# Graph network node features through mean, Möbius, SchNet and final passes

A Trainium2 kernel in raw Bass, and a series of changes to it. Each change is traced through the code, then its result is given.

The kernel runs a chain of passes over edges and nodes; each gathers or loads rows into rotating SBUF slots, computes on some of TensorE, ScalarE, VectorE and GpSimd, and scatters or stores the result to tables in HBM. `pipeline(blocks, slots, eng, stages)` unrolls an engine's stages with a delay, so at pipeline step s a stage of delay d handles step s - d, in slot (s - d) mod `slots`. Semaphores between engines count finished steps from an offset of `CREDIT` = 8: `done(t)` is t + 9, and `freed(t, k)` equals `done(t - k)`, which guards the reuse of a slot. Within one engine, `Steps` counts instructions on a private semaphore: `do` only increments it, `settle(but)` waits for all but the last `but` of them, and `step` does both in full.

## The inputs

The reference program's inputs, by name, type and shape:

~~~text
x: float32 [100000, 128]
src: int32 [50000]
dst: int32 [50000]
edge_attr_20: float32 [50000, 20]
edge_weight: float32 [50000]
L0_gnn_W_self0: float32 [128, 128]
L0_gnn_b_self0: float32 [128]
L0_gnn_W_neigh0: float32 [128, 128]
L0_gnn_W_self1: float32 [128, 128]
L0_gnn_b_self1: float32 [128]
L0_gnn_W_neigh1: float32 [128, 128]
L2_gnn_W_in2f: float32 [128, 128]
L2_gnn_b_in2f: float32 [128]
L2_gnn_W_f1: float32 [128, 20]
L2_gnn_b_f1: float32 [128]
L2_gnn_W_f2: float32 [128, 128]
L2_gnn_b_f2: float32 [128]
L2_gnn_W_o1: float32 [128, 128]
L2_gnn_b_o1: float32 [128]
L2_gnn_W_o2: float32 [128, 128]
L2_gnn_b_o2: float32 [128]
L3_gnn_W: float32 [256, 128]
L3_gnn_b: float32 [128]
~~~

## The kernel

This version passes the check below. Parts that the changes do not touch are left out, as marked.

~~~python
from contextlib import ExitStack
import concourse.bass as bass
from concourse import mybir
P = 128
D = 128
N = 100000
E = 50000
G = 4
S = 7
LANES = P * G
C = S * -(-E // (LANES * S))
MAIN = C // S
TAIL_MAX = E // S + 1
FIELDS = 5
SRC, OUT, CONT, RDEG, DST = range(FIELDS)
PARTS = ((SRC, OUT + 1), (CONT, RDEG + 1), (DST, DST + 1))
E_PAD = LANES * C + C + S * (TAIL_MAX + 1)
NB = 4
BN = P * NB
BATCHES = -(-N // BN)
NP = BATCHES * BN
SN = 4
WITH = BATCHES // C
assert WITH * C == BATCHES
JG = 4
GE = P * JG
JH = JG // 2
HE = P * JH
SG = 4
GROUPS = SG * -(-E // (GE * SG))
RBF = 20
DUMMY = NP
AGG_ROWS = NP + GE + 1
EPS_LN = 1e-5
EPS = 1e-7
ONE_MINUS_SQ = float.fromhex("0x1.fffff8p-1")
F32 = mybir.dt.float32
I32 = mybir.dt.int32
ALU = mybir.AluOpType
ACT = mybir.ActivationFunctionType
AX = mybir.AxisListType.X
RED = bass.bass_isa.ReduceOp
CREDIT = 8
def done(t):
    return t + 1 + CREDIT
def freed(t, k):
    return t + 1 + CREDIT - k
def pipeline(blocks, slots, eng, stages, main=None):
    depth = max(stage[0] for stage in stages)
    every = [stage for stage in stages if len(stage) == 2]
    peel = max(1, -(-depth // slots))
    for s in range(peel * slots):
        for d, f, *_ in stages:
            if s >= d:
                f((s - d) // slots, (s - d) % slots)
    def loop(first, last, stages):
        with eng.Fori(first, last) as b:
            for u in range(slots):
                for d, f, *_ in stages:
                    back = (u - d) // slots
                    f(b + back if back else b, (u - d) % slots)
    if main is not None:
        loop(peel, main, stages)
    loop(peel if main is None else main, blocks, every)
    for s in range(depth):
        for d, f in every:
            if s < d:
                back = (s - d) // slots
                f(blocks + back if back else blocks, (s - d) % slots)
def held(eng, sem, value, hold):
    eng.wait_ge(sem, value)
    eng.sem_inc(hold, 1)
class Steps:
    def __init__(self, eng, sem):
        self.eng, self.sem, self.n = eng, sem, 0
    def do(self, ins):
        ins.then_inc(self.sem, 1)
        self.n += 1
    def settle(self, but=0):
        if self.n > but:
            self.eng.wait_ge(self.sem, self.n - but)
    def step(self, ins):
        self.do(ins)
        self.settle()
    def restart(self):
        if self.n:
            self.settle()
# ... lines 88 to 93 left out
def flat(t):
    return t[:].rearrange("p r d -> p (r d)")
def blocks_of(eng, tail):
    return eng.value_load(tail[0:1, 0:1], min_val=1, max_val=TAIL_MAX + 1) + MAIN
ZC = 2048
def clear_table(eng, table, zeros, cleared):
    line = table.rearrange("n d -> (n d)")
    total, at, count = table.shape[0] * table.shape[1], 0, 0
    while at < total:
        n = min(P * ZC, total - at)
        n -= n % P if n > P else 0
        eng.dma_start(line[at:at + n].rearrange("(p c) -> p c", p=P), zeros[:, 0:n // P]).then_inc(cleared, 16)
        at += n
        count += 1
    return count
def gnn_kernel(nc, a, out):
    x = a["x"]
    with ExitStack() as whole:
        def keep(name, shape, dt=F32):
            return whole.enter_context(nc.sbuf_tensor(name, shape, dt))
        meta = [nc.dram_tensor(f"meta{lo}", [S * (MAIN + TAIL_MAX + 1), P, (hi - lo) * G], I32, kind="Internal").ap()
                for lo, hi in PARTS]
        t_mean, t_part, t_z, x1, x2, x3 = (
            nc.dram_tensor(n, [NP, D], F32, kind="Internal").ap() for n in ("t_mean", "t_part", "t_z", "x1", "x2", "x3"))
        t_agg = nc.dram_tensor("t_agg", [AGG_ROWS, D], F32, kind="Internal").ap()
# ... lines 119 to 135 left out
def prepare(nc, a, meta, zeros, t_mean, ident, consts, tail, w, w_f1, col, biases):
    with ExitStack() as ctx:
# ... lines 138 to 140 left out
        def sb(name, shape, dt=F32):
            return ctx.enter_context(nc.sbuf_tensor(name, shape, dt))
        def sem(name):
            sems.append(nc.alloc_semaphore("pre_" + name))
            return sems[-1]
# ... lines 146 to 153 left out
        W = sb("W", [P, G, C + 2])
        NS = sb("NS", [P, G, C + 1])
        SM = sb("SM", [P, G, C + 1])
# ... lines 157 to 172 left out
        ps = [ctx.enter_context(nc.psum_tensor(f"pre_ps{k}", [P, 512], F32)) for k in range(4)]
# ... lines 174 to 229 left out
        def _(act):
            act.preload_act_table_set("natural_log_exp_and_others")
            act.wait_ge(s_zero, 1)
            count = clear_table(act, t_mean, zeros, s_zeroed)
            act.wait_ge(s_zeroed, 16 * count)
        @block.gpsimd
        def _(pool):
            pool.memset(ident[:], 0.0).then_inc(s_pool, 1)
            held(pool, s_pool, 1, s_hold)
            pool.affine_select(out=ident[:], in_=ident[:], compare_op=ALU.not_equal, fill=1.0, base=0,
                               pattern=[[-1, P]], channel_multiplier=1).then_inc(s_pool, 1)
            held(pool, s_lead, 1, s_hold)
            pool.partition_all_reduce(allr[:, 0:1], lead[:, 0:1], P, RED.max).then_inc(s_red, 1)
            pool.partition_all_reduce(allr[:, 1:2], lead[:, 1:2], P, RED.add).then_inc(s_red, 1)
        @block.tensor
        def _(pe):
            pe.wait_ge(s_w, 16 * 22)
            pe.matmul(ps[0][:, 0:D], raw["s0"][:], raw["s1t"][:], start=True, stop=True).then_inc(s_prod, 1)
            pe.matmul(ps[1][:, 0:D], raw["n0"][:], raw["s1t"][:], start=True, stop=False)
            pe.matmul(ps[1][:, 0:D], raw["s0"][:], raw["n1t"][:], start=False, stop=True).then_inc(s_prod, 1)
            pe.matmul(ps[2][:, 0:D], raw["n0"][:], raw["n1t"][:], start=True, stop=True).then_inc(s_prod, 1)
            pe.wait_ge(s_wide, 1)
            pe.matmul(ps[3][:, 0:D], bwide[:], raw["s1t"][:], start=True, stop=True).then_inc(s_prod, 1)
            pe.matmul(ps[3][:, D:2 * D], bwide[:], raw["n1t"][:], start=True, stop=True).then_inc(s_prod, 1)
# ... lines 254 to 343 left out
def mean_pass(nc, meta, tail, source, table, zeros, tables):
    with ExitStack() as ctx:
# ... lines 346 to 348 left out
        def sb(n, shape, dt=F32):
            return ctx.enter_context(nc.sbuf_tensor("mean_" + n, shape, dt))
        def sem(n):
            sems.append(nc.alloc_semaphore("mean_" + n))
            return sems[-1]
# ... lines 354 to 360 left out
        def _(sp):
            n = blocks_of(sp, tail)
            pipeline(n, S, sp, [(0, lambda b, u: load_meta(sp, mt, meta, b, u, scattered, meta_in, s_hold))])
            for u in range(S):
                held(sp, scattered[u], n * (16 * G), s_hold)
        @block.gpsimd
        def _(pool):
            def gather(b, u):
                held(pool, meta_in[u], b * 48 + 48, s_hold)
                gather_rows(pool, source, mt[u], SRC, msg[u], gathered[u])
            def scatter(b, u):
                held(pool, s_row, done(b * S + u), s_hold)
                scatter_rows(pool, table, mt[u], row[u], scattered[u])
            pipeline(blocks_of(pool, tail), S, pool, [(0, gather), (3, scatter)])
        @block.vector
        def _(dve):
            n = blocks_of(dve, tail)
            dve.memset(run[S - 1][:], 0.0).then_inc(s_sum, CREDIT)
            with dve.Fori(0, n) as b:
                for u in range(S):
                    dve.wait_ge(gathered[u], b * (16 * G) + 16 * G)
                    dve.wait_ge(s_row, freed(b * S + u, S))
                    dve.wait_ge(s_sum, done(b * S + u - 1))
                    for g in range(G):
                        ins = dve.scalar_tensor_tensor(run[u][:, g, :], run[u - 1][:, g, :], mf[u][:, CONT, g:g + 1],
                                                       msg[u][:, g, :], ALU.mult, ALU.add)
                    ins.then_inc(s_sum, 1)
        @block.scalar
        def _(act):
            n = blocks_of(act, tail)
            act.sem_inc(s_row, CREDIT)
            count = sum(clear_table(act, t[NP:], zeros, s_zeroed) for t in tables if t.shape[0] > NP)
            def clear(b, u):
                rows = NP // C
                for t in tables:
                    act.dma_start(t[bass.ds((b * S + u) * rows, rows)].rearrange("(p r) d -> p (r d)", p=P),
                                  zeros[:, 0:rows * D // P]).then_inc(s_zeroed, 16)
            def scale(b, u):
                act.wait_ge(s_sum, done(b * S + u))
                act.wait_ge(meta_in[u], b * 48 + 48)
                for g in range(G):
                    ins = act.activation(row[u][:, g, :], run[u][:, g, :], ACT.Copy, scale=mf[u][:, RDEG, g:g + 1])
                ins.then_inc(s_row, 1)
            pipeline(n, S, act, [(0, clear, True), (0, scale)], MAIN)
            act.wait_ge(s_zeroed, 16 * (count + len(tables) * C))
def second_mean_pass(nc, meta, tail, x, t_mean, t_part, t_z, ident, w):
    with ExitStack() as ctx:
# ... lines 408 to 410 left out
        def sb(n, shape, dt=F32):
            return ctx.enter_context(nc.sbuf_tensor("two_" + n, shape, dt))
        def sem(n):
            sems.append(nc.alloc_semaphore("two_" + n))
            return sems[-1]
        H = range(WITH)
# ... lines 417 to 422 left out
        p_x, p_m, p_v = ([ctx.enter_context(nc.psum_tensor(f"two_{n}{h}", [P, BN], F32)) for h in H] for n in "xmv")
        p_r, p_z = (ctx.enter_context(nc.psum_tensor(f"two_{n}", [P, BN], F32)) for n in ("pr", "pz"))
# ... lines 425 to 429 left out
        def step(b, u):
            return b * S + u
# ... lines 432 to 458 left out
        def _(pool):
            def gather(b, u):
                held(pool, meta_in[u], b * 48 + 48, s_hold)
                gather_rows(pool, t_mean, mt[u], SRC, msg[u], gathered[u])
            def scatter(b, u):
                held(pool, s_z, done(step(b, u)), s_hold)
                scatter_rows(pool, t_z, mt[u], zr[u], scattered[u])
            pipeline(blocks_of(pool, tail), S, pool, [(0, gather), (3, scatter)])
# ... lines 467 to 572 left out
def sage_nodes(nc, t_part, t_z, x1, x2):
    with ExitStack() as ctx:
# ... lines 575 to 577 left out
        def sb(n, shape, dt=F32):
            return ctx.enter_context(nc.sbuf_tensor("sage_" + n, shape, dt))
        def sem(n):
            sems.append(nc.alloc_semaphore("sage_" + n))
            return sems[-1]
# ... lines 583 to 589 left out
        IT = BATCHES // SN
        block = ctx.enter_context(nc.Block())
        @block.sync
        def _(sp):
            def load(i, u):
                held(sp, s_v, freed(i * SN + u, SN), s_hold)
                sp.dma_start(flat(part[u]), node_view(t_part, i * SN + u)).then_inc(loaded[u], 16)
                sp.dma_start(flat(z[u]), node_view(t_z, i * SN + u)).then_inc(loaded[u], 16)
            pipeline(IT, SN, sp, [(0, load)])
# ... lines 599 to 629 left out
        def _(dve):
            c = Steps(dve, s_dve)
            for s in (s_v, s_st, s_nb):
                dve.sem_inc(s, CREDIT)
            def values(i, u):
                t = i * SN + u
                dve.wait_ge(loaded[u], i * 32 + 32)
                dve.wait_ge(s_o1, freed(t, SN))
                dve.tensor_tensor(v[u][:], part[u][:], z[u][:], ALU.add).then_inc(s_v, 1)
                dve.wait_ge(s_v, done(t))
                norm_factors_begin(dve, c, v[u], st[u], mv[u], arg[u]).then_inc(s_st, 1)
                c.restart()
            def bias(i, u):
                dve.wait_ge(s_rs, done(i * SN + u))
                dve.scalar_tensor_tensor(rs[u][:, 2, :], mv[u][:, :, 0], -1.0, rs[u][:, 0, :], ALU.mult, ALU.mult).then_inc(s_nb, 1)
            pipeline(IT, SN, dve, [(0, values), (1, bias)])
        @block.gpsimd
        def _(pool):
            pool.sem_inc(s_o2, CREDIT)
            def double(i, u):
                held(pool, s_o1, done(i * SN + u), s_hold)
                held(pool, stored[u], i * 32 + CREDIT, s_hold)
                pool.tensor_tensor(o2[u][:], o1[u][:], lanes_of(rs[u][:, 1, :], NB), ALU.mult).then_inc(s_o2, 1)
            pipeline(IT, SN, pool, [(0, double)])
def mobius_pass(nc, meta, tail, x1, x2, consts):
    with ExitStack() as ctx:
# ... lines 656 to 658 left out
        def sb(n, shape, dt=F32):
            return ctx.enter_context(nc.sbuf_tensor("mob_" + n, shape, dt))
        def sem(n):
            sems.append(nc.alloc_semaphore("mob_" + n))
            return sems[-1]
# ... lines 664 to 683 left out
        def _(sp):
            n = blocks_of(sp, tail)
            pipeline(n, S, sp, [(0, lambda b, u: load_meta(sp, mt, meta, b, u, scattered, meta_in, s_hold))])
            for u in range(S):
                held(sp, scattered[u], n * (16 * G), s_hold)
        @block.gpsimd
        def _(pool):
            def gather(b, u):
                held(pool, meta_in[u], b * 48 + 48, s_hold)
                gather_rows(pool, x1, mt[u], SRC, xs[u], gathered[u])
                gather_rows(pool, x1, mt[u], DST, xd[u], gathered[u])
            def scatter(b, u):
                held(pool, s_row, done(b * S + u), s_hold)
                scatter_rows(pool, x2, mt[u], row[u], scattered[u])
            pipeline(blocks_of(pool, tail), S, pool, [(0, gather), (5, scatter)])
        @block.scalar
        def _(act):
# ... lines 701 to 704 left out
            def square(k, src, u):
                for g in range(G):
                    ins = act.activation(junk[:, k, g, :], src[u][:, g, :], ACT.Square, accum_out=nrm[u][:, k, g:g + 1])
                return ins
            def squares(b, u):
                t = b * S + u
                act.wait_ge(gathered[u], b * (32 * G) + 32 * G)
                act.wait_ge(s_nb, freed(t, S))
                act.wait_ge(s_sq, done(t - 1))
                square(0, xs, u)
                square(1, xd, u).then_inc(s_sq, 1)
            def message_part(b, u):
                act.wait_ge(s_ab, done(b * S + u))
                for g in range(G):
                    ins = act.activation(msg[u][:, g, :], xd[u][:, g, :], ACT.Copy, scale=q[u][:, 7, g:g + 1])
                ins.then_inc(s_part, 1)
            def message_square(b, u):
                act.wait_ge(s_msg, done(b * S + u))
                act.wait_ge(s_msq, done(b * S + u - 1))
                square(2, msg, u).then_inc(s_msq, 1)
            def run_square(b, u):
                act.wait_ge(s_run, done(b * S + u))
                act.wait_ge(s_rsq, done(b * S + u - 1))
                square(3, run, u).then_inc(s_rsq, 1)
            def logs(b, u):
                act.wait_ge(s_cd, done(b * S + u))
                c.step(act.activation(lg[u][:, 1, :], lg[u][:, 0, :], ACT.Ln))
                c.step(act.activation(lg[u][:, 2, :], lg[u][:, 1, :], ACT.Exp, scale=0.5))
                c.do(act.activation(lg[u][:, 4, :], lg[u][:, 0, :], ACT.Ln, bias=one, scale=-1.0))
                act.activation(lg[u][:, 3, :], lg[u][:, 2, :], ACT.Ln, bias=one).then_inc(s_log, 1)
                c.restart()
            def exps(b, u):
                act.wait_ge(s_arg, done(b * S + u))
                act.activation(q[u][:, 10, :], q[u][:, 9, :], ACT.Exp).then_inc(s_exp, 1)
            def value_part(b, u):
                act.wait_ge(s_vc, done(b * S + u))
                for g in range(G):
                    ins = act.activation(v[u][:, g, :], run[u][:, g, :], ACT.Copy, scale=q[u][:, 21, g:g + 1])
                ins.then_inc(s_vpart, 1)
            def rstd(b, u):
                act.wait_ge(s_st, done(b * S + u))
                c.step(act.activation(rs[u][:, 0, :], mv[u][:, :, 1], ACT.Ln, bias=eps_ln))
                act.activation(rs[u][:, 1, :], rs[u][:, 0, :], ACT.Exp, scale=-0.5).then_inc(s_rs, 1)
                c.restart()
            def norm(b, u):
                act.wait_ge(s_nb, done(b * S + u))
                act.wait_ge(meta_in[u], b * 48 + 48)
                for g in range(G):
                    ins = act.activation(row[u][:, g, :], v[u][:, g, :], ACT.Identity, bias=rs[u][:, 2, g:g + 1], scale=rs[u][:, 1, g:g + 1])
                ins.then_inc(s_row, 1)
            pipeline(blocks_of(act, tail), S, act,
                     [(4, exps), (1, message_part), (0, squares), (4, value_part), (1, message_square), (4, rstd),
                      (3, logs), (2, run_square), (4, norm)])
        @block.vector
        def _(dve):
            c = Steps(dve, s_dve)
            c.do(dve.memset(run[S - 1][:], 0.0))
            c.step(dve.memset(nrm[S - 1][:, 3, :], 0.0))
            c.restart()
# ... lines 764 to 766 left out
            def message_factors(b, u):
                dve.wait_ge(gathered[u], b * (32 * G) + 32 * G)
                dve.wait_ge(s_row, freed(b * S + u, S))
                k = q[u]
                dve.wait_ge(s_sq, done(b * S + u))
                c.do(tt(k[:, 2, :], nrm[u][:, 0, :], nrm[u][:, 1, :], ALU.mult))
                for g in range(G):
                    c.do(dve.tensor_tensor_reduce(out=prod_m[:, g, :], in0=xs[u][:, g, :], in1=xd[u][:, g, :], scale=1.0,
                                                  scalar=0.0, op0=ALU.mult, op1=ALU.add, accum_out=k[:, 0, g:g + 1]))
                c.settle()
                c.do(ts(k[:, 1, :], k[:, 0, :], -2.0, 1.0, ALU.mult, ALU.add))
                c.settle()
                c.step(tt(k[:, 2, :], k[:, 2, :], k[:, 1, :], ALU.add))
                c.do(tt(k[:, 3, :], k[:, 1, :], nrm[u][:, 1, :], ALU.add))
                c.step(ts(k[:, 2, :], k[:, 2, :], EPS, None, ALU.max))
                c.step(dve.reciprocal(k[:, 5, :], k[:, 2, :]))
                c.do(tt(k[:, 6, :], k[:, 3, :], k[:, 5, :], ALU.mult))
                stt(k[:, 7, :], nrm[u][:, 0, :], -1.0, k[:, 5, :], ALU.add, ALU.mult).then_inc(s_ab, 1)
            def messages(b, u):
                c.settle()
# ... lines 787 to 789 left out
                ins.then_inc(s_msg, 1)
            def scan(b, u):
                t = b * S + u
                dve.wait_ge(s_msq, done(t))
                dve.wait_ge(s_run, done(t - 1))
                prev, cont, m2 = run[u - 1], mf[u][:, CONT, :], nrm[u][:, 2, :]
                if not (isinstance(b, int) and b == 0 and u == 0):
                    dve.wait_ge(s_rsq, done(t - 1))
                c.do(tt(sc[:, 1, :], nrm[u - 1][:, 3, :], cont, ALU.mult))
                for g in range(G):
                    c.do(dve.tensor_tensor_reduce(out=prod_s[:, g, :], in0=prev[:, g, :], in1=msg[u][:, g, :], scale=1.0,
                                                  scalar=0.0, op0=ALU.mult, op1=ALU.add, accum_out=sc[:, 0, g:g + 1]))
                c.settle(but=G)
                c.do(ts(sc[:, 6, :], sc[:, 1, :], -1.0, 1.0, ALU.mult, ALU.add))
                c.do(tt(sc[:, 4, :], sc[:, 1, :], m2, ALU.mult))
                c.settle(but=2)
                c.step(stt(sc[:, 2, :], sc[:, 0, :], 2.0, cont, ALU.mult, ALU.mult))
                c.do(stt(sc[:, 3, :], sc[:, 2, :], 1.0, m2, ALU.add, ALU.add))
                c.step(stt(sc[:, 5, :], sc[:, 2, :], 1.0, sc[:, 4, :], ALU.add, ALU.add))
                c.step(ts(sc[:, 5, :], sc[:, 5, :], EPS, None, ALU.max))
                c.do(tt(sc[:, 3, :], sc[:, 3, :], cont, ALU.mult))
                c.step(dve.reciprocal(sc[:, 7, :], sc[:, 5, :]))
# ... lines 812 to 817 left out
            def clip(b, u):
                dve.wait_ge(s_rsq, done(b * S + u))
                ts(lg[u][:, 0, :], nrm[u][:, 3, :], EPS * EPS, ONE_MINUS_SQ, ALU.max, ALU.min).then_inc(s_cd, 1)
            def arguments(b, u):
                dve.wait_ge(s_log, done(b * S + u))
                k = q[u]
                c.step(stt(k[:, 8, :], lg[u][:, 3, :], 2.0, lg[u][:, 4, :], ALU.mult, ALU.subtract))
                tt(k[:, 9, :], k[:, 8, :], mf[u][:, RDEG, :], ALU.mult).then_inc(s_arg, 1)
            def value_factors(b, u):
                k = q[u]
                r2, x2n = nrm[u][:, 3, :], nrm[u][:, 1, :]
                c.do(dve.reciprocal(k[:, 12, :], lg[u][:, 2, :]))
                c.do(tt(k[:, 16, :], x2n, r2, ALU.mult))
                c.do(ts(k[:, 17, :], x2n, -1.0, 1.0, ALU.mult, ALU.add))
                for g in range(G):
                    c.do(dve.tensor_tensor_reduce(out=prod_v[:, g, :], in0=xd[u][:, g, :], in1=run[u][:, g, :], scale=1.0,
                                                  scalar=0.0, op0=ALU.mult, op1=ALU.add, accum_out=k[:, 11, g:g + 1]))
                c.settle(but=2 + G)
                c.step(stt(k[:, 12, :], r2, EPS * EPS, k[:, 12, :], ALU.is_gt, ALU.mult))
                dve.wait_ge(s_exp, done(b * S + u))
                c.step(ts(k[:, 13, :], k[:, 10, :], 1.0, None, ALU.add))
                c.do(stt(k[:, 14, :], k[:, 10, :], -1.0, k[:, 12, :], ALU.add, ALU.mult))
                c.step(dve.reciprocal(k[:, 13, :], k[:, 13, :]))
                c.step(tt(k[:, 13, :], k[:, 14, :], k[:, 13, :], ALU.mult))
                c.do(tt(k[:, 14, :], k[:, 13, :], k[:, 13, :], ALU.mult))
                c.do(stt(k[:, 15, :], k[:, 13, :], 2.0, k[:, 11, :], ALU.mult, ALU.mult))
                c.settle()
                c.do(tt(k[:, 16, :], k[:, 16, :], k[:, 14, :], ALU.mult))
                c.do(tt(k[:, 18, :], r2, k[:, 14, :], ALU.mult))
                c.settle()
                c.do(stt(k[:, 16, :], k[:, 15, :], 1.0, k[:, 16, :], ALU.add, ALU.add))
                c.do(tt(k[:, 17, :], k[:, 17, :], k[:, 13, :], ALU.mult))
                c.do(stt(k[:, 18, :], k[:, 15, :], 1.0, k[:, 18, :], ALU.add, ALU.add))
                c.settle()
                c.step(ts(k[:, 16, :], k[:, 16, :], EPS, None, ALU.max))
                c.step(dve.reciprocal(k[:, 19, :], k[:, 16, :]))
                c.do(tt(k[:, 20, :], k[:, 18, :], k[:, 19, :], ALU.mult))
                tt(k[:, 21, :], k[:, 17, :], k[:, 19, :], ALU.mult).then_inc(s_vc, 1)
            def values(b, u):
                k = q[u]
                c.settle()
# ... lines 859 to 866 left out
                for g in range(G):
                    ins = dve.bn_aggr(out=mv[u][:, g, :], in_=st[u][:, g, :])
                ins.then_inc(s_st, 1)
            def bias(b, u):
                dve.wait_ge(s_rs, done(b * S + u))
                stt(rs[u][:, 2, :], mv[u][:, :, 0], -1.0, rs[u][:, 1, :], ALU.mult, ALU.mult).then_inc(s_nb, 1)
                c.restart()
            pipeline(blocks_of(dve, tail), S, dve,
                     [(4, arguments), (1, message_factors), (4, value_factors), (1, messages), (4, values), (3, clip),
                      (2, scan), (4, bias)])
def schnet_edges(nc, a, x2, t_agg, ident, w, w_f1, col, biases, half, one):
    with ExitStack() as ctx:
# ... lines 879 to 881 left out
        def sb(n, shape, dt=F32):
            return ctx.enter_context(nc.sbuf_tensor("se_" + n, shape, dt))
        def sem(n):
            sems.append(nc.alloc_semaphore("se_" + n))
            return sems[-1]
        RG = range(SG)
# ... lines 888 to 908 left out
        p_t, p_z, p_w, p_h = (ctx.enter_context(nc.psum_tensor(f"se_p{k}", [P, GE], F32)) for k in "tzwh")
        p_s = [ctx.enter_context(nc.psum_tensor(f"se_s{k}", [P, GE], F32)) for k in range(2)]
# ... lines 911 to 917 left out
        IT = GROUPS // SG
        block = ctx.enter_context(nc.Block())
        @block.sync
        def _(sp):
            def load(i, u):
                t = i * SG + u
                if not (isinstance(i, int) and i == 0):
                    held(sp, added[u], i * (16 * JG), s_hold)
                held(sp, s_z, freed(t, SG), s_hold)
                held(sp, s_wij, freed(t, SG), s_hold)
                held(sp, s_eq, freed(t, SG), s_hold)
                held(sp, s_msg, freed(t, SG), s_hold)
                sp.dma_start(ic[u][:], a["e_idx"][bass.ds(t * P, P)]).then_inc(cols_in[u], 16)
                sp.dma_start(wc[u][:], a["e_w"][bass.ds(t * P, P)]).then_inc(rest_in[u], 16)
                sp.dma_start(ft[u][:], a["attr_t"][:, bass.ds(t * GE, GE)]).then_inc(rest_in[u], 16)
                sp.dma_start(srow[u][:], a["src_row"][bass.ds(t, 1)].to_broadcast([P, GE])).then_inc(rest_in[u], 16)
            pipeline(IT, SG, sp, [(0, load)])
            for u in RG:
                held(sp, added[u], 16 * JG * IT, s_hold)
# ... lines 937 to 970 left out
        def _(pe):
            for s in (s_tr, s_h, s_z, s_w, s_sum):
                pe.sem_inc(s, CREDIT)
            def filters(i, u):
                t = i * SG + u
                pe.wait_ge(rest_in[u], i * 48 + 48)
                pe.wait_ge(s_sp, freed(t, 1))
                pe.wait_ge(s_abs, freed(t, 1))
                pe.matmul(p_z[:], w_f1[:], ft[u][:], start=True, stop=True).then_inc(s_z, 1)
# ... lines 980 to 1010 left out
        def _(act):
# ... lines 1012 to 1015 left out
            def softplus(i, u):
                t = i * SG + u
                act.wait_ge(s_z, done(t))
                act.wait_ge(s_sp, freed(t, SG))
                act.activation(ab[u][:], p_z[:], ACT.Abs, bias=col[:, 0:1]).then_inc(s_abs, 1)
                act.wait_ge(s_abs, done(t))
                c.step(act.activation(ab[u][:], ab[u][:], ACT.Exp, scale=-1.0))
                act.activation(ab[u][:], ab[u][:], ACT.Ln, bias=half, scale=0.5).then_inc(s_ln, 1)
                act.wait_ge(s_tr, done(t))
                act.wait_ge(s_h, freed(t, SG))
                act.activation(xt[u][:], p_t[:], ACT.Copy).then_inc(s_xt, 1)
# ... lines 1027 to 1041 left out
        def _(dve):
# ... lines 1043 to 1061 left out
            def hidden_bias(i, u):
# ... lines 1063 to 1065 left out
                dve.tensor_tensor(hb[u][:], p_h[:].rearrange("p (j d) -> p j d", j=JG), over_rows(biases[:, 0, :], JG),
                                  ALU.add).then_inc(s_hb, 1)
            def softplus_sum(i, u):
                t = i * SG + u
                dve.wait_ge(s_abs, done(t))
                dve.wait_ge(s_w, freed(t, SG))
                c.step(dve.tensor_scalar(sp_t[u][:], p_z[:], col[:, 0:1], 0.0, ALU.add, ALU.max))
                dve.wait_ge(s_ln, done(t))
                dve.tensor_tensor(sp_t[u][:], sp_t[u][:], ab[u][:], ALU.add).then_inc(s_sp, 1)
            def first(i, u):
                t = i * SG + u
# ... lines 1077 to 1096 left out
def schnet_nodes(nc, x2, t_agg, x3, out, ident, w, col, bias_o2, half):
    with ExitStack() as ctx:
# ... lines 1099 to 1101 left out
        def sb(n, shape, dt=F32):
            return ctx.enter_context(nc.sbuf_tensor("sn_" + n, shape, dt))
        def sem(n):
            sems.append(nc.alloc_semaphore("sn_" + n))
            return sems[-1]
# ... lines 1107 to 1117 left out
        o = [sb(f"o{u}", [P, NB, D]) for u in R4]
        o2 = [sb(f"o2{u}", [P, NB, D]) for u in R4]
        p_t, p_z, p_o = ([ctx.enter_context(nc.psum_tensor(f"sn_p{k}{m}", [P, BN], F32)) for m in range(2)] for k in "tzo")
        agg_in = [sem(f"agg_in{u}") for u in R4]
        x_in = [sem(f"x_in{u}") for u in R4]
        stored = [sem(f"stored{u}") for u in R4]
        s_tr, s_at, s_z, s_abs, s_ln, s_sp, s_mm, s_v, s_st, s_rs, s_nb, s_o, s_o2, s_xb, s_olast = (
            sem(k) for k in ("tr", "at", "z", "abs", "ln", "sp", "mm", "v", "st", "rs", "nb", "o", "o2", "xb", "olast"))
        s_dve, s_act, s_hold = sem("dve"), sem("act"), sem("hold")
        IT = BATCHES // SN
        block = ctx.enter_context(nc.Block())
        @block.sync
        def _(sp):
            def load_agg(i, u):
                t = i * SN + u
                held(sp, s_tr, freed(t, SN), s_hold)
                sp.dma_start(flat(ag[u]), node_view(t_agg, t)).then_inc(agg_in[u], 16)
            def load_x(i, u):
                t = i * SN + u
                held(sp, s_v, freed(t, SN), s_hold)
                sp.dma_start(flat(xi[u]), node_view(x2, t)).then_inc(x_in[u], 16)
            pipeline(IT, SN, sp, [(0, load_agg), (3, load_x)])
        @block.tensor
        def _(pe):
            for s in (s_tr, s_z, s_mm):
                pe.sem_inc(s, CREDIT)
            def transposes(i, u):
                t = i * SN + u
                pe.wait_ge(agg_in[u], i * 16 + 16)
                pe.wait_ge(s_at, freed(t, 2))
                for j in range(NB):
                    ins = pe.transpose(p_t[u % 2][:, j * P:(j + 1) * P], ag[u][:, j, :], ident[:])
                ins.then_inc(s_tr, 1)
            def hidden(i, u):
                t = i * SN + u
                pe.wait_ge(s_at, done(t))
                pe.wait_ge(s_abs, freed(t, 2))
                pe.wait_ge(s_sp, freed(t, 2))
                pe.matmul(p_z[u % 2][:], w["o1"][:], at[u][:], start=True, stop=True).then_inc(s_z, 1)
            def outputs(i, u):
                t = i * SN + u
                pe.wait_ge(s_sp, done(t))
                pe.wait_ge(s_v, freed(t, 2))
                for j in range(NB):
                    ins = pe.matmul(p_o[u % 2][:, j * D:(j + 1) * D], sp_t[u][:, j * P:(j + 1) * P], w["o2"][:],
                                    start=True, stop=True)
                ins.then_inc(s_mm, 1)
            pipeline(IT, SN, pe, [(4, outputs), (0, transposes), (1, hidden)])
        @block.scalar
        def _(act):
# ... lines 1168 to 1171 left out
            def copy(i, u):
                t = i * SN + u
                act.wait_ge(s_tr, done(t))
                act.wait_ge(s_z, freed(t, SN))
                act.activation(at[u][:], p_t[u % 2][:], ACT.Copy).then_inc(s_at, 1)
            def softplus(i, u):
                t = i * SN + u
                act.wait_ge(s_z, done(t))
                act.wait_ge(s_sp, freed(t, SN))
                act.activation(ab[u][:], p_z[u % 2][:], ACT.Abs, bias=col[:, 1:2]).then_inc(s_abs, 1)
                act.wait_ge(s_abs, done(t))
                c.step(act.activation(ab[u][:], ab[u][:], ACT.Exp, scale=-1.0))
                act.activation(ab[u][:], ab[u][:], ACT.Ln, bias=half, scale=0.5).then_inc(s_ln, 1)
                c.restart()
            def roots(i, u):
                t = i * SN + u
                act.wait_ge(s_st, done(t))
                act.wait_ge(s_o2, freed(t, SN))
                norm_factors_root(act, c, arg[u], rs[u]).then_inc(s_rs, 1)
                c.restart()
            def norm(i, u):
                act.wait_ge(s_nb, done(i * SN + u))
                act.wait_ge(stored[u], i * 32 + CREDIT)
                for j in range(NB - 1):
                    ins = act.activation(o[u][:, j, :], v[u][:, j, :], ACT.Identity, bias=rs[u][:, 2, j:j + 1], scale=rs[u][:, 0, j:j + 1])
                ins.then_inc(s_o, 1)
            def store(i, u):
                t = i * SN + u
                act.wait_ge(s_o, done(t))
                act.wait_ge(s_olast, done(t))
                act.dma_start(node_view(x3, t), flat(o[u])).then_inc(stored[u], 16)
                act.wait_ge(s_o2, done(t))
                act.dma_start(node_view(out, t), flat(o2[u])).then_inc(stored[u], 16)
            pipeline(IT, SN, act, [(2, softplus), (0, copy), (8, norm), (9, store), (6, roots)])
            for u in R4:
                act.wait_ge(stored[u], 32 * IT + CREDIT)
        @block.vector
        def _(dve):
            c = Steps(dve, s_dve)
            for s in (s_sp, s_v, s_st, s_nb, s_olast):
                dve.sem_inc(s, CREDIT)
            def softplus_sum(i, u):
                t = i * SN + u
                dve.wait_ge(s_abs, done(t))
                dve.wait_ge(s_mm, freed(t, SN))
                c.step(dve.tensor_scalar(sp_t[u][:], p_z[u % 2][:], col[:, 1:2], 0.0, ALU.add, ALU.max))
                dve.wait_ge(s_ln, done(t))
                dve.tensor_tensor(sp_t[u][:], sp_t[u][:], ab[u][:], ALU.add).then_inc(s_sp, 1)
            def values(i, u):
                t = i * SN + u
                dve.wait_ge(s_mm, done(t))
                dve.wait_ge(s_xb, done(t))
                dve.wait_ge(s_o, freed(t, SN))
                dve.wait_ge(s_olast, freed(t, SN))
                dve.tensor_tensor(flat(v[u]), p_o[u % 2][:], flat(xi[u]), ALU.add).then_inc(s_v, 1)
                dve.wait_ge(s_v, done(t))
                norm_factors_begin(dve, c, v[u], st[u], mv[u], arg[u]).then_inc(s_st, 1)
                c.restart()
            def bias(i, u):
                dve.wait_ge(s_rs, done(i * SN + u))
                dve.scalar_tensor_tensor(rs[u][:, 2, :], mv[u][:, :, 0], -1.0, rs[u][:, 0, :], ALU.mult, ALU.mult).then_inc(s_nb, 1)
            def norm_last(i, u):
                dve.wait_ge(s_nb, done(i * SN + u))
                dve.wait_ge(stored[u], i * 32 + CREDIT)
                j = NB - 1
                dve.tensor_scalar(o[u][:, j, :], v[u][:, j, :], rs[u][:, 0, j:j + 1], rs[u][:, 2, j:j + 1], ALU.mult,
                                  ALU.add).then_inc(s_olast, 1)
            pipeline(IT, SN, dve, [(3, softplus_sum), (5, values), (7, bias), (8, norm_last)])
        @block.gpsimd
        def _(pool):
            pool.sem_inc(s_o2, CREDIT)
            pool.sem_inc(s_xb, CREDIT)
            def residual(i, u):
                held(pool, x_in[u], i * 16 + 16, s_hold)
                pool.tensor_tensor(xi[u][:], xi[u][:], over_rows(bias_o2, NB), ALU.add).then_inc(s_xb, 1)
            def double(i, u):
                held(pool, s_o, done(i * SN + u), s_hold)
                held(pool, s_olast, done(i * SN + u), s_hold)
                held(pool, stored[u], i * 32 + CREDIT, s_hold)
                pool.tensor_tensor(o2[u][:], o[u][:], lanes_of(rs[u][:, 1, :], NB), ALU.mult).then_inc(s_o2, 1)
            pipeline(IT, SN, pool, [(4, residual), (8, double)])
def last_pass(nc, meta, tail, x3, out, ident, w, bias3, consts):
    with ExitStack() as ctx:
        sems = []
        ctx.callback(nc.all_engine_barrier)
        ctx.callback(nc.clear_and_free_semaphores, sems)
        def sb(n, shape, dt=F32):
            return ctx.enter_context(nc.sbuf_tensor("last_" + n, shape, dt))
        def sem(n):
            sems.append(nc.alloc_semaphore("last_" + n))
            return sems[-1]
# ... lines 1263 to 1269 left out
        p_x, p_r, p_z = (ctx.enter_context(nc.psum_tensor(f"last_{n}", [P, G * D], F32)) for n in "xrz")
# ... lines 1271 to 1276 left out
        def step(b, u):
            return b * S + u
        @block.sync
        def _(sp):
            n = blocks_of(sp, tail)
            pipeline(n, S, sp, [(0, lambda b, u: load_meta(sp, mt, meta, b, u, scattered, meta_in, s_hold))])
            for u in range(S):
                held(sp, scattered[u], n * (16 * G), s_hold)
        @block.gpsimd
        def _(pool):
            def gather(b, u):
                held(pool, meta_in[u], b * 48 + 48, s_hold)
                gather_rows(pool, x3, mt[u], SRC, msg[u], gathered[u])
                gather_rows(pool, x3, mt[u], DST, xd[u], gathered[u])
            def scatter(b, u):
                held(pool, s_o, done(step(b, u)), s_hold)
                scatter_rows(pool, out, mt[u], o[u], scattered[u])
            pipeline(blocks_of(pool, tail), S, pool, [(0, gather), (3, scatter)])
        @block.tensor
        def _(pe):
            for s in (s_tr, s_mm):
                pe.sem_inc(s, CREDIT)
            def transposes(b, u):
                pe.wait_ge(gathered[u], b * (32 * G) + 32 * G)
                pe.wait_ge(s_row, done(step(b, u)))
                pe.wait_ge(s_t, freed(step(b, u), 1))
                for src, bank in ((xd, p_x), (row, p_r)):
                    for g in range(G):
                        ins = pe.transpose(bank[:, g * P:(g + 1) * P], src[u][:, g, :], ident[:])
                ins.then_inc(s_tr, 1)
            def products(b, u):
                pe.wait_ge(s_t, done(step(b, u)))
                pe.wait_ge(s_z, freed(step(b, u), 1))
                for g in range(G):
                    pe.matmul(p_z[:, g * D:(g + 1) * D], xt[:, g * P:(g + 1) * P], w["h3"][:], start=True, stop=False)
                    ins = pe.matmul(p_z[:, g * D:(g + 1) * D], rt[:, g * P:(g + 1) * P], w["c3"][:], start=False, stop=True)
                ins.then_inc(s_mm, 1)
            pipeline(blocks_of(pe, tail), S, pe, [(1, transposes), (1, products)])
        @block.scalar
        def _(act):
# ... lines 1317 to 1320 left out
            def copies(b, u):
                act.wait_ge(s_tr, done(step(b, u)))
                act.wait_ge(s_mm, freed(step(b, u), 1))
                act.activation(xt[:], p_x[:], ACT.Copy)
                act.activation(rt[:], p_r[:], ACT.Copy).then_inc(s_t, 1)
            def scale(b, u):
                act.wait_ge(s_sum, done(step(b, u)))
                act.wait_ge(s_tr, freed(step(b, u), S))
                for g in range(G):
                    ins = act.activation(row[u][:, g, :], run[u][:, g, :], ACT.Copy, scale=mf[u][:, RDEG, g:g + 1])
                ins.then_inc(s_row, 1)
            def rstd(b, u):
                act.wait_ge(s_st, done(step(b, u)))
                c.step(act.activation(rs[u][:, 0, :], mv[u][:, :, 1], ACT.Ln, bias=eps_ln))
                act.activation(rs[u][:, 1, :], rs[u][:, 0, :], ACT.Exp, scale=-0.5).then_inc(s_rs, 1)
                c.restart()
            def norm(b, u):
                act.wait_ge(s_nb, done(step(b, u)))
                act.wait_ge(meta_in[u], b * 48 + 48)
                for g in range(G):
                    ins = act.activation(o[u][:, g, :], v[u][:, g, :], ACT.Identity, bias=rs[u][:, 2, g:g + 1], scale=rs[u][:, 1, g:g + 1])
                ins.then_inc(s_o, 1)
            pipeline(blocks_of(act, tail), S, act, [(1, copies), (0, scale), (2, norm), (1, rstd)])
        @block.vector
        def _(dve):
# ... lines 1346 to 1349 left out
            def sums(b, u):
# ... lines 1351 to 1356 left out
                ins.then_inc(s_sum, 1)
            def values(b, u):
                dve.wait_ge(s_mm, done(step(b, u)))
                dve.wait_ge(s_o, freed(step(b, u), S))
                dve.tensor_tensor(v[u][:], p_z[:].rearrange("p (g d) -> p g d", g=G), over_rows(bias3, G),
                                  ALU.add).then_inc(s_z, 1)
                dve.wait_ge(s_z, done(step(b, u)))
                c.step(dve.scalar_tensor_tensor(v[u][:], v[u][:], 0.0, xd[u][:], ALU.max, ALU.add))
                for g in range(G):
                    c.do(dve.bn_stats(out=st[u][:, g, :], in_=v[u][:, g, :]))
                c.settle()
                for g in range(G):
                    ins = dve.bn_aggr(out=mv[u][:, g, :], in_=st[u][:, g, :])
                ins.then_inc(s_st, 1)
                c.restart()
            def bias(b, u):
                dve.wait_ge(s_rs, done(step(b, u)))
                dve.scalar_tensor_tensor(rs[u][:, 2, :], mv[u][:, :, 0], -1.0, rs[u][:, 1, :], ALU.mult,
                                         ALU.mult).then_inc(s_nb, 1)
            pipeline(blocks_of(dve, tail), S, dve, [(2, bias), (0, sums), (1, values)])
def kernel(**inputs):
# ... lines 1378 to 1385 left out
    EG = GROUPS * GE
# ... lines 1387 to 1419 left out
    for name, value in arrays.items():
        value = np.ascontiguousarray(value)
        feeds["in_" + name] = value
        aps[name] = nc.dram_tensor("in_" + name, value.shape, mybir.dt.from_np(value.dtype), kind="ExternalInput").ap()
    out = nc.dram_tensor("out_nodes", [NP, D], F32, kind="ExternalOutput").ap()
# ... lines 1425 to 1428 left out
~~~

## The check

Each version is built for the chip and then run in the instruction-level simulator with its race detector on. The run must end, and the outputs must be finite and agree with the reference within bounds. A version can fail by a data race (a PSUM bank conflict among them), a semaphore race, a deadlock, NaN or inf, wrong values, a read of memory that it has not written, or a refusal by the build. The simulator fills memory that was never written with NaN and refuses most reads of bytes that still belong to an earlier tile.

## Change 1, to the kernel above

~~~diff
--- before.py
+++ after.py
@@ -753,7 +753,7 @@
                     ins = act.activation(row[u][:, g, :], v[u][:, g, :], ACT.Identity, bias=rs[u][:, 2, g:g + 1], scale=rs[u][:, 1, g:g + 1])
                 ins.then_inc(s_row, 1)
             pipeline(blocks_of(act, tail), S, act,
-                     [(4, exps), (1, message_part), (0, squares), (4, value_part), (1, message_square), (4, rstd),
+                     [(4, exps), (0, squares), (1, message_part), (4, value_part), (1, message_square), (4, rstd),
                       (3, logs), (2, run_square), (4, norm)])
         @block.vector
         def _(dve):
@@ -1121,8 +1121,8 @@
         agg_in = [sem(f"agg_in{u}") for u in R4]
         x_in = [sem(f"x_in{u}") for u in R4]
         stored = [sem(f"stored{u}") for u in R4]
-        s_tr, s_at, s_z, s_abs, s_ln, s_sp, s_mm, s_v, s_st, s_rs, s_nb, s_o, s_o2, s_xb, s_olast = (
-            sem(k) for k in ("tr", "at", "z", "abs", "ln", "sp", "mm", "v", "st", "rs", "nb", "o", "o2", "xb", "olast"))
+        s_tr, s_at, s_z, s_abs, s_ln, s_sp, s_mm, s_v, s_st, s_rs, s_nb, s_o, s_o2, s_xb = (
+            sem(k) for k in ("tr", "at", "z", "abs", "ln", "sp", "mm", "v", "st", "rs", "nb", "o", "o2", "xb"))
         s_dve, s_act, s_hold = sem("dve"), sem("act"), sem("hold")
         IT = BATCHES // SN
         block = ctx.enter_context(nc.Block())
@@ -1192,13 +1192,12 @@
             def norm(i, u):
                 act.wait_ge(s_nb, done(i * SN + u))
                 act.wait_ge(stored[u], i * 32 + CREDIT)
-                for j in range(NB - 1):
+                for j in range(NB):
                     ins = act.activation(o[u][:, j, :], v[u][:, j, :], ACT.Identity, bias=rs[u][:, 2, j:j + 1], scale=rs[u][:, 0, j:j + 1])
                 ins.then_inc(s_o, 1)
             def store(i, u):
                 t = i * SN + u
                 act.wait_ge(s_o, done(t))
-                act.wait_ge(s_olast, done(t))
                 act.dma_start(node_view(x3, t), flat(o[u])).then_inc(stored[u], 16)
                 act.wait_ge(s_o2, done(t))
                 act.dma_start(node_view(out, t), flat(o2[u])).then_inc(stored[u], 16)
@@ -1208,7 +1207,7 @@
         @block.vector
         def _(dve):
             c = Steps(dve, s_dve)
-            for s in (s_sp, s_v, s_st, s_nb, s_olast):
+            for s in (s_sp, s_v, s_st, s_nb):
                 dve.sem_inc(s, CREDIT)
             def softplus_sum(i, u):
                 t = i * SN + u
@@ -1222,7 +1221,6 @@
                 dve.wait_ge(s_mm, done(t))
                 dve.wait_ge(s_xb, done(t))
                 dve.wait_ge(s_o, freed(t, SN))
-                dve.wait_ge(s_olast, freed(t, SN))
                 dve.tensor_tensor(flat(v[u]), p_o[u % 2][:], flat(xi[u]), ALU.add).then_inc(s_v, 1)
                 dve.wait_ge(s_v, done(t))
                 norm_factors_begin(dve, c, v[u], st[u], mv[u], arg[u]).then_inc(s_st, 1)
@@ -1230,13 +1228,7 @@
             def bias(i, u):
                 dve.wait_ge(s_rs, done(i * SN + u))
                 dve.scalar_tensor_tensor(rs[u][:, 2, :], mv[u][:, :, 0], -1.0, rs[u][:, 0, :], ALU.mult, ALU.mult).then_inc(s_nb, 1)
-            def norm_last(i, u):
-                dve.wait_ge(s_nb, done(i * SN + u))
-                dve.wait_ge(stored[u], i * 32 + CREDIT)
-                j = NB - 1
-                dve.tensor_scalar(o[u][:, j, :], v[u][:, j, :], rs[u][:, 0, j:j + 1], rs[u][:, 2, j:j + 1], ALU.mult,
-                                  ALU.add).then_inc(s_olast, 1)
-            pipeline(IT, SN, dve, [(3, softplus_sum), (5, values), (7, bias), (8, norm_last)])
+            pipeline(IT, SN, dve, [(3, softplus_sum), (5, values), (7, bias)])
         @block.gpsimd
         def _(pool):
             pool.sem_inc(s_o2, CREDIT)
@@ -1246,7 +1238,6 @@
                 pool.tensor_tensor(xi[u][:], xi[u][:], over_rows(bias_o2, NB), ALU.add).then_inc(s_xb, 1)
             def double(i, u):
                 held(pool, s_o, done(i * SN + u), s_hold)
-                held(pool, s_olast, done(i * SN + u), s_hold)
                 held(pool, stored[u], i * 32 + CREDIT, s_hold)
                 pool.tensor_tensor(o2[u][:], o[u][:], lanes_of(rs[u][:, 1, :], NB), ALU.mult).then_inc(s_o2, 1)
             pipeline(IT, SN, pool, [(4, residual), (8, double)])
~~~

In `schnet_nodes` the change deletes `norm_last` and `s_olast` and has ScalarE's `norm` write all `NB` rows of `o[u]`; in `mobius_pass` it issues `squares` ahead of `message_part`. Two things are to be checked: whether `s_o` alone orders every reader of `o[u]` and the reuse of `v[u]`, and whether the waits in `squares` and `message_part` can all be met in the new order.

`norm` now loops `for j in range(NB)`, and the activation for j = 3 carries `ins.then_inc(s_o, 1)`. The Trainium skill's PSUM page calls ScalarE's queue strict FIFO, so that increment stands behind all four rows. The store to `x3` waits for `s_o` at `done(t)`, and so does `double`. `values` refills `v[u]` once `s_o` reaches `freed(t, SN)` = t + 5 = `done(t - 4)`, the `norm` of the same slot one trip earlier. `norm` rewrites `o[u]` after `stored[u]` reaches 32i + 8; the second of those stores waits for `s_o2`, so `double` has read it.

At step s of `mobius_pass`, `squares` waits for `s_sq` at `done(s - 1)`, raised one ScalarE step before, and `s_nb` at `done(s - 7)`, raised at VectorE step s - 3. GpSimd issues its gather behind the scatter of s - 6, which needs `norm` of ScalarE step s - 2. `message_part` for s - 1 needs `message_factors`, which needs `squares` of s - 1. `arguments`, ahead of it on VectorE, needs `logs` from ScalarE step s - 1. No wait needs a later ScalarE instruction.

Verdict: it passes the check.

Result: the version passed the check.

## Change 2, on top of change 1

~~~diff
--- before.py
+++ after.py
@@ -76,9 +76,9 @@
     def do(self, ins):
         ins.then_inc(self.sem, 1)
         self.n += 1
-    def settle(self, but=0):
-        if self.n > but:
-            self.eng.wait_ge(self.sem, self.n - but)
+    def settle(self):
+        if self.n:
+            self.eng.wait_ge(self.sem, self.n)
     def step(self, ins):
         self.do(ins)
         self.settle()
@@ -753,7 +753,7 @@
                     ins = act.activation(row[u][:, g, :], v[u][:, g, :], ACT.Identity, bias=rs[u][:, 2, g:g + 1], scale=rs[u][:, 1, g:g + 1])
                 ins.then_inc(s_row, 1)
             pipeline(blocks_of(act, tail), S, act,
-                     [(4, exps), (0, squares), (1, message_part), (4, value_part), (1, message_square), (4, rstd),
+                     [(4, exps), (1, message_part), (0, squares), (4, value_part), (1, message_square), (4, rstd),
                       (3, logs), (2, run_square), (4, norm)])
         @block.vector
         def _(dve):
@@ -775,7 +775,8 @@
                                                   scalar=0.0, op0=ALU.mult, op1=ALU.add, accum_out=k[:, 0, g:g + 1]))
                 c.settle()
                 c.do(ts(k[:, 1, :], k[:, 0, :], -2.0, 1.0, ALU.mult, ALU.add))
-                c.settle()
+                dve.wait_ge(s_sq, done(b * S + u))
+                c.step(tt(k[:, 2, :], nrm[u][:, 0, :], nrm[u][:, 1, :], ALU.mult))
                 c.step(tt(k[:, 2, :], k[:, 2, :], k[:, 1, :], ALU.add))
                 c.do(tt(k[:, 3, :], k[:, 1, :], nrm[u][:, 1, :], ALU.add))
                 c.step(ts(k[:, 2, :], k[:, 2, :], EPS, None, ALU.max))
@@ -793,16 +794,14 @@
                 dve.wait_ge(s_msq, done(t))
                 dve.wait_ge(s_run, done(t - 1))
                 prev, cont, m2 = run[u - 1], mf[u][:, CONT, :], nrm[u][:, 2, :]
+                for g in range(G):
+                    c.do(dve.tensor_tensor_reduce(out=prod_s[:, g, :], in0=prev[:, g, :], in1=msg[u][:, g, :], scale=1.0,
+                                                  scalar=0.0, op0=ALU.mult, op1=ALU.add, accum_out=sc[:, 0, g:g + 1]))
                 if not (isinstance(b, int) and b == 0 and u == 0):
                     dve.wait_ge(s_rsq, done(t - 1))
-                c.do(tt(sc[:, 1, :], nrm[u - 1][:, 3, :], cont, ALU.mult))
-                for g in range(G):
-                    c.do(dve.tensor_tensor_reduce(out=prod_s[:, g, :], in0=prev[:, g, :], in1=msg[u][:, g, :], scale=1.0,
-                                                  scalar=0.0, op0=ALU.mult, op1=ALU.add, accum_out=sc[:, 0, g:g + 1]))
-                c.settle(but=G)
+                c.step(tt(sc[:, 1, :], nrm[u - 1][:, 3, :], cont, ALU.mult))
                 c.do(ts(sc[:, 6, :], sc[:, 1, :], -1.0, 1.0, ALU.mult, ALU.add))
                 c.do(tt(sc[:, 4, :], sc[:, 1, :], m2, ALU.mult))
-                c.settle(but=2)
                 c.step(stt(sc[:, 2, :], sc[:, 0, :], 2.0, cont, ALU.mult, ALU.mult))
                 c.do(stt(sc[:, 3, :], sc[:, 2, :], 1.0, m2, ALU.add, ALU.add))
                 c.step(stt(sc[:, 5, :], sc[:, 2, :], 1.0, sc[:, 4, :], ALU.add, ALU.add))
@@ -825,30 +824,25 @@
                 tt(k[:, 9, :], k[:, 8, :], mf[u][:, RDEG, :], ALU.mult).then_inc(s_arg, 1)
             def value_factors(b, u):
                 k = q[u]
-                r2, x2n = nrm[u][:, 3, :], nrm[u][:, 1, :]
-                c.do(dve.reciprocal(k[:, 12, :], lg[u][:, 2, :]))
-                c.do(tt(k[:, 16, :], x2n, r2, ALU.mult))
-                c.do(ts(k[:, 17, :], x2n, -1.0, 1.0, ALU.mult, ALU.add))
                 for g in range(G):
                     c.do(dve.tensor_tensor_reduce(out=prod_v[:, g, :], in0=xd[u][:, g, :], in1=run[u][:, g, :], scale=1.0,
                                                   scalar=0.0, op0=ALU.mult, op1=ALU.add, accum_out=k[:, 11, g:g + 1]))
-                c.settle(but=2 + G)
-                c.step(stt(k[:, 12, :], r2, EPS * EPS, k[:, 12, :], ALU.is_gt, ALU.mult))
+                c.do(dve.reciprocal(k[:, 12, :], lg[u][:, 2, :]))
                 dve.wait_ge(s_exp, done(b * S + u))
                 c.step(ts(k[:, 13, :], k[:, 10, :], 1.0, None, ALU.add))
-                c.do(stt(k[:, 14, :], k[:, 10, :], -1.0, k[:, 12, :], ALU.add, ALU.mult))
                 c.step(dve.reciprocal(k[:, 13, :], k[:, 13, :]))
-                c.step(tt(k[:, 13, :], k[:, 14, :], k[:, 13, :], ALU.mult))
+                c.step(stt(k[:, 13, :], k[:, 10, :], -1.0, k[:, 13, :], ALU.add, ALU.mult))
+                c.step(tt(k[:, 13, :], k[:, 13, :], k[:, 12, :], ALU.mult))
+                c.step(stt(k[:, 13, :], nrm[u][:, 3, :], EPS * EPS, k[:, 13, :], ALU.is_gt, ALU.mult))
                 c.do(tt(k[:, 14, :], k[:, 13, :], k[:, 13, :], ALU.mult))
-                c.do(stt(k[:, 15, :], k[:, 13, :], 2.0, k[:, 11, :], ALU.mult, ALU.mult))
-                c.settle()
-                c.do(tt(k[:, 16, :], k[:, 16, :], k[:, 14, :], ALU.mult))
-                c.do(tt(k[:, 18, :], r2, k[:, 14, :], ALU.mult))
-                c.settle()
-                c.do(stt(k[:, 16, :], k[:, 15, :], 1.0, k[:, 16, :], ALU.add, ALU.add))
-                c.do(tt(k[:, 17, :], k[:, 17, :], k[:, 13, :], ALU.mult))
-                c.do(stt(k[:, 18, :], k[:, 15, :], 1.0, k[:, 18, :], ALU.add, ALU.add))
-                c.settle()
+                c.step(tt(k[:, 15, :], k[:, 13, :], k[:, 11, :], ALU.mult))
+                c.do(tt(k[:, 14, :], k[:, 14, :], nrm[u][:, 3, :], ALU.mult))
+                c.do(ts(k[:, 17, :], nrm[u][:, 1, :], -1.0, 1.0, ALU.mult, ALU.add))
+                c.step(ts(k[:, 15, :], k[:, 15, :], 2.0, 1.0, ALU.mult, ALU.add))
+                c.do(tt(k[:, 16, :], nrm[u][:, 1, :], k[:, 14, :], ALU.mult))
+                c.do(tt(k[:, 18, :], k[:, 15, :], k[:, 14, :], ALU.add))
+                c.step(tt(k[:, 17, :], k[:, 17, :], k[:, 13, :], ALU.mult))
+                c.step(tt(k[:, 16, :], k[:, 16, :], k[:, 15, :], ALU.add))
                 c.step(ts(k[:, 16, :], k[:, 16, :], EPS, None, ALU.max))
                 c.step(dve.reciprocal(k[:, 19, :], k[:, 16, :]))
                 c.do(tt(k[:, 20, :], k[:, 18, :], k[:, 19, :], ALU.mult))
~~~

The change drops `but` from `settle`, recomputes `k[:, 2, :]` in `message_factors`, moves the `prod_s` reductions first in `scan`, rewrites `value_factors`, and issues `message_part` before `squares`. Two things are to be checked: whether each of `k[:, 11, :]` to `k[:, 18, :]` is settled before it is read, and whether `run[u - 1]` and `sc[:, 0, :]` are complete before `scan` reads them.

In `value_factors` four reductions write `k[:, 11, :]` and a reciprocal writes `k[:, 12, :]`; the `c.step` that first writes `k[:, 13, :]` waits for the full count, so all three are complete. Each later write of 13 is a `c.step`. The first write of 14 is covered by the step on 15, the second write of 14 and the first of 17 by the next step on 15, and 16 and 18 by the step on 17. With a for the final 13, 14 is a²·r2 and 15 is 2·a·k11 + 1, so 16 and 18 hold the sums of the version it starts from. In `message_factors`, `c.settle()` separates the two products written to `k[:, 2, :]`, and the `c.step` on the second also covers `k[:, 1, :]` before the sum reads both.

In `scan`, `dve.wait_ge(s_run, done(t - 1))` precedes the reductions that read `run[u - 1]`. At t = 0 that is `run[S - 1]`, whose memset is settled by the `c.step` after it. The step on `sc[:, 1, :]` waits for all four reductions before `sc[:, 0, :]` is read. `message_part` for s - 1 needs `squares` of s - 1 and, through `arguments` ahead of `message_factors`, `logs` of s - 4, both issued one ScalarE step before; the stage order is again that of the first version, which passed.

Verdict: it passes the check.

Result: the version passed the check.

## Change 3, on top of change 2

~~~diff
--- before.py
+++ after.py
@@ -753,8 +753,8 @@
                     ins = act.activation(row[u][:, g, :], v[u][:, g, :], ACT.Identity, bias=rs[u][:, 2, g:g + 1], scale=rs[u][:, 1, g:g + 1])
                 ins.then_inc(s_row, 1)
             pipeline(blocks_of(act, tail), S, act,
-                     [(4, exps), (1, message_part), (0, squares), (4, value_part), (1, message_square), (4, rstd),
-                      (3, logs), (2, run_square), (4, norm)])
+                     [(0, squares), (4, exps), (1, message_part), (4, value_part), (1, message_square), (4, rstd),
+                      (2, run_square), (3, logs), (4, norm)])
         @block.vector
         def _(dve):
             c = Steps(dve, s_dve)
@@ -775,8 +775,7 @@
                                                   scalar=0.0, op0=ALU.mult, op1=ALU.add, accum_out=k[:, 0, g:g + 1]))
                 c.settle()
                 c.do(ts(k[:, 1, :], k[:, 0, :], -2.0, 1.0, ALU.mult, ALU.add))
-                dve.wait_ge(s_sq, done(b * S + u))
-                c.step(tt(k[:, 2, :], nrm[u][:, 0, :], nrm[u][:, 1, :], ALU.mult))
+                c.settle()
                 c.step(tt(k[:, 2, :], k[:, 2, :], k[:, 1, :], ALU.add))
                 c.do(tt(k[:, 3, :], k[:, 1, :], nrm[u][:, 1, :], ALU.add))
                 c.step(ts(k[:, 2, :], k[:, 2, :], EPS, None, ALU.max))
~~~

The change puts `squares` first and `run_square` ahead of `logs` in ScalarE's stage list, and replaces the repeated `s_sq` wait and product in `message_factors` with `c.settle()`. Two things are to be checked: whether every ScalarE wait in the new order can be met by VectorE's stage order, and whether the remaining product in `k[:, 2, :]` is valid and settled when `k[:, 1, :]` is added.

At step s VectorE issues `arguments`, `message_factors`, `value_factors`, `messages`, `values`, `clip`, `scan`, `bias`. ScalarE's `squares` for s needs `s_sq` at `done(s - 1)` from its own previous step, `s_nb` at `done(s - 7)` from VectorE step s - 3, and a gather queued behind the scatter of s - 6, fed by `norm` at ScalarE step s - 2. Then `exps` needs `arguments`, `message_part` needs `message_factors`, `value_part` needs `value_factors`, `message_square` needs `messages` and `rstd` needs `values`.

`run_square` for s - 2 needs `scan`, which waits for `s_msq` of s - 2 and `s_rsq` of s - 3; `clip`, ahead of `scan`, needs `s_rsq` of s - 3. ScalarE raised both counts in step s - 1. `logs` needs that same `clip`, and `norm` needs `bias`, which needs the earlier `rstd`. No circle closes.

In `message_factors` the `s_sq` wait stands before the product into `k[:, 2, :]`. The full `c.settle()` after the four reductions covers that product and `k[:, 0, :]`; the new one covers `k[:, 1, :]`. The sum therefore reads two finished operands.

Verdict: it passes the check.

Result: the version passed the check.

## Change 4, on top of change 1

~~~diff
--- before.py
+++ after.py
@@ -799,10 +799,11 @@
                 for g in range(G):
                     c.do(dve.tensor_tensor_reduce(out=prod_s[:, g, :], in0=prev[:, g, :], in1=msg[u][:, g, :], scale=1.0,
                                                   scalar=0.0, op0=ALU.mult, op1=ALU.add, accum_out=sc[:, 0, g:g + 1]))
-                c.settle(but=G)
+                if not (isinstance(b, int) and b == 0 and u == 0):
+                    dve.wait_ge(s_rsq, done(t - 1))
+                c.step(tt(sc[:, 1, :], nrm[u - 1][:, 3, :], cont, ALU.mult))
                 c.do(ts(sc[:, 6, :], sc[:, 1, :], -1.0, 1.0, ALU.mult, ALU.add))
                 c.do(tt(sc[:, 4, :], sc[:, 1, :], m2, ALU.mult))
-                c.settle(but=2)
                 c.step(stt(sc[:, 2, :], sc[:, 0, :], 2.0, cont, ALU.mult, ALU.mult))
                 c.do(stt(sc[:, 3, :], sc[:, 2, :], 1.0, m2, ALU.add, ALU.add))
                 c.step(stt(sc[:, 5, :], sc[:, 2, :], 1.0, sc[:, 4, :], ALU.add, ALU.add))
~~~

In `scan` the change replaces `c.settle(but=G)` with a second `s_rsq` wait and a second computation of `sc[:, 1, :]` through `c.step`, and removes `c.settle(but=2)`. Two things are to be checked: whether the first write of `sc[:, 1, :]` is ordered before the second, and whether `sc[:, 0, :]` is complete before the instruction that writes `sc[:, 2, :]` reads it.

`c.do(tt(sc[:, 1, :], nrm[u - 1][:, 3, :], cont, ALU.mult))` raises VectorE's own count from n to n + 1 and waits for nothing. Four reductions take it to n + 5. The deleted `c.settle(but=G)` waited there for n + 5 - 4 = n + 1, the product. In its place stands `dve.wait_ge(s_rsq, done(t - 1))`, on a semaphore that ScalarE's `run_square` raises, at a value already awaited above; for b = 0 and u = 0 the condition skips it altogether. Then `c.step` writes `sc[:, 1, :]` again. Its wait for n + 6 follows its own issue, so no semaphore wait orders the first write before the second. This occurs in the first `scan`, at t = 0.

That wait for n + 6 does cover the four reductions, so `sc[:, 0, :]` is complete before the instruction that writes `sc[:, 2, :]`, and the removed `c.settle(but=2)` is not missed.

Both writes carry the same product of unchanged operands, so a chip would hold the same bytes. The check's detector still sees two unordered writes of `sc[:, 1, :]`.

Verdict: it fails with a data race.

Result: the version failed with a data race.

~~~text
RaceCondition: Single-core race (core 0)
WRITE(mob_sc) without proper synchronization with prior op WRITE(mob_sc) which is DVE instruction #4282, but this WRITE is only synchronized with DVE instructions through #4277.
Prior Instruction I-6831 : DVE TensorTensor wait:S[mob_run]>=8 out=[dt.float32@mob_sc_set+4:[[40, 128], [1, 4]]] in=[dt.float32@mob_nrm6_set+12:[[16, 128], [1, 4]], dt.float32@mob_mt0_set+8:[[20, 128], [1, 4]]] op=AluOpType.mult  update:S[mob_dve]++1
Current Instruction I-6836 : DVE TensorTensor out=[dt.float32@mob_sc_set+4:[[40, 128], [1, 4]]] in=[dt.float32@mob_nrm6_set+12:[[16, 128], [1, 4]], dt.float32@mob_mt0_set+8:[[20, 128], [1, 4]]] op=AluOpType.mult  update:S[mob_dve]++1
~~~

## Change 5, on top of change 1

~~~diff
--- before.py
+++ after.py
@@ -799,10 +799,9 @@
                 for g in range(G):
                     c.do(dve.tensor_tensor_reduce(out=prod_s[:, g, :], in0=prev[:, g, :], in1=msg[u][:, g, :], scale=1.0,
                                                   scalar=0.0, op0=ALU.mult, op1=ALU.add, accum_out=sc[:, 0, g:g + 1]))
-                c.settle(but=G)
+                c.settle()
                 c.do(ts(sc[:, 6, :], sc[:, 1, :], -1.0, 1.0, ALU.mult, ALU.add))
                 c.do(tt(sc[:, 4, :], sc[:, 1, :], m2, ALU.mult))
-                c.settle(but=2)
                 c.step(stt(sc[:, 2, :], sc[:, 0, :], 2.0, cont, ALU.mult, ALU.mult))
                 c.do(stt(sc[:, 3, :], sc[:, 2, :], 1.0, m2, ALU.add, ALU.add))
                 c.step(stt(sc[:, 5, :], sc[:, 2, :], 1.0, sc[:, 4, :], ALU.add, ALU.add))
~~~

In `scan` the change turns `c.settle(but=G)` into a full `c.settle()` after the `prod_s` reductions and removes the later `c.settle(but=2)`. Two things are to be checked: whether all `G` accumulations into `sc[:, 0, :]` are complete before the instruction writing `sc[:, 2, :]` reads them, and whether `sc[:, 4, :]` and `sc[:, 6, :]` are settled before their readers.

Let n be VectorE's own count on entry to these lines. The product into `sc[:, 1, :]` is n + 1 and the `G` = 4 reductions, each accumulating one column of `sc[:, 0, :]`, are n + 2 to n + 5. The new `c.settle()` waits for n + 5, so the product and all four columns are complete. The instructions writing `sc[:, 6, :]` and `sc[:, 4, :]`, n + 6 and n + 7, read only the finished `sc[:, 1, :]` and `m2`. The deleted `c.settle(but=2)` waited for n + 7 - 2 = n + 5, a value the wait above has reached. The instruction writing `sc[:, 2, :]` reads `sc[:, 0, :]` and `cont`, both complete.

That instruction is a `c.step` and waits for n + 8, which covers `sc[:, 4, :]` and `sc[:, 6, :]`. The printed reader of `sc[:, 4, :]`, the `stt` that writes `sc[:, 5, :]`, comes after this wait, and so does everything later in `scan`. The full wait asks only for increments of instructions already ahead of it on VectorE, so it can be met.

Verdict: it passes the check.

Result: the version passed the check.
